# Second-layer bias moved from a VectorE add to a float32r matmul that opens the PSUM accumulation group

A Trainium2 kernel in raw Bass, reviewed for correctness before it was run.

## The reference

~~~python
import numpy as np
import jax
import jax.numpy as jnp
def _softmax(x, axis=-1):
    return jax.nn.softmax(x, axis=axis)
def _gelu(x):
    return jax.nn.gelu(x, approximate=True)
def _silu(x):
    return jax.nn.silu(x)
def _sigmoid(x):
    return jax.nn.sigmoid(x)
def _layernorm(x, axis=-1, eps=1e-05):
    m = jnp.mean(x, axis=axis, keepdims=True)
    v = jnp.var(x, axis=axis, keepdims=True)
    return (x - m) / jnp.sqrt(v + eps)
def _scatter_add(tgt, idx, src, axis=0):
    return tgt.at[idx].add(src)
def _segment_sum(src, seg, n):
    return jax.ops.segment_sum(src, seg, n)
kernel_name = 'mk_gnn_resnorm_d1_gnn_r8_304728'
def setup_inputs(seed: int=0):
    np.random.seed(seed)
    _w = jnp.asarray
    def _rec_inputs():
        import jax
        import jax.numpy as jnp
        _gk = jax.random.key(seed)
        x = -0.000202 + 1 * jax.random.normal(jax.random.fold_in(_gk, 1), (12500, 64), jnp.float32)
        src = jax.random.randint(jax.random.fold_in(_gk, 2), (400000,), 0, 12500, jnp.int32)
        dst = jax.random.randint(jax.random.fold_in(_gk, 3), (400000,), 0, 12500, jnp.int32)
        _o = jnp.argsort(dst, stable=True)
        src = src[_o]
        dst = dst[_o]
        edge_attr_16 = 0.000196303 + 1.00016 * jax.random.normal(jax.random.fold_in(_gk, 11), (400000, 16), jnp.float32)
        return (x, src, dst, edge_attr_16)
    x, src, dst, edge_attr_16 = _rec_inputs()
    def _L0_gnn_setup():
        import jax, jax.numpy as jnp
        import numpy as np
        N_NODES = 12500
        N_EDGES = 200000
        HIDDEN = 64
        EDGE_DIM = 16
        key = jax.random.key(seed)
        ks = jax.random.split(key, 9)
        x = jax.random.normal(ks[0], (N_NODES, HIDDEN), dtype=jnp.float32)
        edge_index = jax.random.randint(ks[1], (2, N_EDGES), 0, N_NODES, dtype=jnp.int32)
        edge_attr = jax.random.normal(ks[2], (N_EDGES, EDGE_DIM), dtype=jnp.float32)
        s1 = 1.0 / np.sqrt(HIDDEN * 2 + EDGE_DIM)
        s2 = 1.0 / np.sqrt(HIDDEN)
        s3 = 1.0 / np.sqrt(HIDDEN * 2)
        W1 = jax.random.uniform(ks[3], (HIDDEN * 2 + EDGE_DIM, HIDDEN), jnp.float32, -s1, s1)
        b1 = jax.random.uniform(ks[4], (HIDDEN,), jnp.float32, -s1, s1)
        W2 = jax.random.uniform(ks[5], (HIDDEN, HIDDEN), jnp.float32, -s2, s2)
        b2 = jax.random.uniform(ks[6], (HIDDEN,), jnp.float32, -s2, s2)
        W3 = jax.random.uniform(ks[7], (HIDDEN * 2, HIDDEN), jnp.float32, -s3, s3)
        b3 = jax.random.uniform(ks[8], (HIDDEN,), jnp.float32, -s3, s3)
        return {'x': x, 'edge_index': edge_index, 'edge_attr': edge_attr, 'W1': W1, 'b1': b1, 'W2': W2, 'b2': b2, 'W3': W3, 'b3': b3}
    _L0_gnn_all = _L0_gnn_setup()
    _L0_gnn_in = {k: v for k, v in _L0_gnn_all.items() if k in ('W1', 'b1', 'W2', 'b2', 'W3', 'b3')}
    del _L0_gnn_all
    return {'x': x, 'src': src, 'dst': dst, 'edge_attr_16': edge_attr_16, 'L0_gnn_W1': _L0_gnn_in['W1'], 'L0_gnn_b1': _L0_gnn_in['b1'], 'L0_gnn_W2': _L0_gnn_in['W2'], 'L0_gnn_b2': _L0_gnn_in['b2'], 'L0_gnn_W3': _L0_gnn_in['W3'], 'L0_gnn_b3': _L0_gnn_in['b3']}
def reference(x, src, dst, edge_attr_16, L0_gnn_W1, L0_gnn_b1, L0_gnn_W2, L0_gnn_b2, L0_gnn_W3, L0_gnn_b3):
    import jax
    import jax.numpy as jnp
    def _L0_gnn_ref(x, edge_index, edge_attr, W1, b1, W2, b2, W3, b3):
        import jax, jax.numpy as jnp
        import numpy as np
        N_NODES = 12500
        N_EDGES = 200000
        HIDDEN = 64
        EDGE_DIM = 16
        src, dst = (edge_index[0], edge_index[1])
        m_in = jnp.concatenate([x[src], x[dst], edge_attr], axis=-1)
        h = jax.nn.silu(m_in @ W1 + b1)
        messages = jax.nn.silu(h @ W2 + b2)
        agg = jax.ops.segment_sum(messages, dst, num_segments=x.shape[0])
        node_in = jnp.concatenate([x, agg], axis=-1)
        return jax.nn.silu(node_in @ W3 + b3)
    edge_index = jnp.stack([src, dst])
    x = _layernorm(x + _L0_gnn_ref(x, edge_index, edge_attr_16, L0_gnn_W1, L0_gnn_b1, L0_gnn_W2, L0_gnn_b2, L0_gnn_W3, L0_gnn_b3), axis=-1)
    return x
_drawn_inputs = setup_inputs
def setup_inputs(seed=0):
    import zlib
    import numpy as np
    out = dict(_drawn_inputs(seed))
    spreads = {}
    factors = {}
    for name, (base, spread) in spreads.items():
        noise = np.random.default_rng([zlib.crc32(name.encode()), seed]).standard_normal(out[name].shape)
        drawn = base * np.exp(spread * noise) if base else spread * noise
        out[name] = jnp.asarray(drawn.astype(out[name].dtype))
    for name, factor in factors.items():
        out[name] = (out[name] * factor).astype(out[name].dtype)
    return out
~~~

## The kernel before

This version passed the check below.

Parts that the change does not touch are left out, as marked.

~~~python
import concourse.bass as bass
import concourse.mybir as mybir
from contextlib import ExitStack
def gnn_layer(nc, x, src, dst, edge_attr, W1, b1, W2, b2, W3, b3, out):
    F32, I32, F32R = mybir.dt.float32, mybir.dt.int32, mybir.dt.float32r
    ALU, ACT, AX = mybir.AluOpType, mybir.ActivationFunctionType, mybir.AxisListType
    P = 128
    N, H = x.shape
    E, D = edge_attr.shape
    T = 8
    HT = T // 2
    G = P * T
    FULL = E // G
    TT = (E - FULL * G) // P
    assert 0 < TT < T and E == FULL * G + TT * P and 2 * H == P and T * D == P
    NG = FULL + 1
    WIN = P - H - D
    LASTW = N - WIN
    IOTA, KEYS = slice(WIN, 2 * WIN), slice(2 * WIN, 2 * WIN + P)
    UPD = slice(KEYS.stop, HT * P)
    OH, XS, EA = slice(0, WIN), slice(WIN, WIN + H), slice(WIN + H, P)
    NT = -(-N // P)
    NPAD = NT * P
    N0 = (NT - 1) * P
    NREM = N - N0
    EPS = 1e-5
    C = HT * P
    B = 24
    BODIES = FULL // B
    S = 12
    CH = 8
    RING = 3
    NW = 6
    LEAD = 4
    CHUNKS = FULL // CH
    assert B % S == 0 and B == CH * RING and B % NW == 0 and FULL - CHUNKS * CH < CH - 1 and FULL > BODIES * B
    LT = B * G * N // (E * P)
    LN = LT * P
    PER_GROUP = LN // B
    LOTS = BODIES - 1
    LAST_T = NT - LOTS * LT
    SETTLED = 4
    LOT_READ, LOT_SUM, LOT_SILU, LOT_MEAN, LOT_SQ, LOT_STD, LOT_NORM, LOT_STORE = 8, (9, 10), 12, 12, 13, 21, 22, 23
    LOT_LOAD = 2
    LH = LT // 2
    assert LN % B == 0 and LT % 2 == 0 and LAST_T == T and LT < T and SETTLED <= LOT_READ - 2
    QF = FULL // P
    QR = FULL - QF * P
    Q = QF + 1
    PER_BODY = 22
    PICKED = T - 1
    PARTS = 2
    ROW_SETS = 3
    HB = C // H
    ROUNDS = 2
    PICK_BANKS = 3
    PLACES = ROUNDS * HB
    SETS = -(-NT // PLACES)
    PIECES = [(r, c) for r in range(ROUNDS) for c in range(SETS) if c * PLACES + r * HB < NT]
    NP = len(PIECES)
    FIRST = 3
    ROW_MASK, PLACE_SHIFT = P - 1, (PLACES - 1).bit_length()
    PLACE_MASK = P * (PLACES - 1)
    SET_MASK = P * ((1 << (SETS - 1).bit_length()) - 1)
# ... lines 65 to 69 left out
    PICKS = 0
    while spot(ended(PICKS, ROUNDS - 1)) + LEAD + 1 < FULL:
        PICKS += 1
    BEGUN = [spot(n * NP) for n in range(PICKS)]
    TARGET = [spot(ended(n, ROUNDS - 1)) + LEAD + 1 for n in range(PICKS)]
    PICK_OF = {g: n for n, g in enumerate(TARGET)}
    assert len(set(BEGUN)) == len(PICK_OF) == PICKS and all(e - NP * (ROW_SETS - 1) < n * NP for n in range(PICKS)
                                                            for e in [ended(n, ROUNDS - 1)])
    KEYS_IN, ROWS_IN = ({b - back: n for n, b in enumerate(BEGUN)} for back in (2, 2))
    FIND_IN = {BEGUN[n] - 3: TARGET[n] // CH for n in range(PICKS) if n == 0 or TARGET[n - 1] // CH < TARGET[n] // CH}
    HALF_STEP = PER_BODY * NP // (2 * B)
# ... lines 81 to 83 left out
    READ_IN = {}
# ... lines 85 to 98 left out
    with ctx:
        def sb(name, shape, dt=F32):
            return ctx.enter_context(nc.sbuf_tensor(name, shape, dt))
        def pb(name, banks=()):
            return ctx.enter_context(nc.psum_tensor(name, [P, *banks, C], F32))
        def sem(name):
            return ctx.enter_context(nc.semaphore(name))
        node_d = nc.dram_tensor("node_terms", [NPAD, 2 * H], F32, kind="Internal").ap()
        sums = sb("sums", [P, NPAD])
        parts = sb("parts", [P, PARTS, NT, H], F32R)
        edge_in = sb("edge_in", [P, S, T, P])
        src_i = sb("src_i", [P, RING, CH, T], I32)
# ... lines 111 to 114 left out
        changes = [sums[:, Q * G + NT * H + i * G:Q * G + NT * H + (i + 1) * G] for i in range(2)]
        assert (Q + 2) * G + NT * H <= NPAD
        X_AT, X_END = Q * G, Q * G + NT * H
        X_MID = (X_AT + X_END) // 2
        CHECKED = 5 + 3 * (Q + 1)
        CASTS = 12
        ident = sb("ident", [P, P])
        iota = sb("iota", [P, P])
        ones = sb("ones", [P, P])
        zero_col = sb("zero_col", [P, 1])
        w_in = sb("w_in", [P, NW, H])
        w_dst = sb("w_dst", [P, H])
        w_node = sb("w_node", [P, 2, 2, H])
        b_node = sb("b_node", [P, 2, H])
        w2_bd = sb("w2_bd", [P, P])
        w3a = sb("w3a", [P, H])
        b1_col = sb("b1_col", [P, 1])
        b2_rep = sb("b2_rep", [P, H])
        base_bc = sb("base_bc", [P, Q * P])
        base_i = sb("base_i", [1, Q * P], I32)
        no_node = sb("no_node", [P, T], I32)
        hi = sb("hi", [P, Q])
        lo = sb("lo", [P, Q])
        base_g = sb("base_g", [P, Q])
        base_diag = sb("base_diag", [P, Q, P])
        early = sb("early", [P, Q])
        outside = sb("outside", [P, 2])
        outside_all = sb("outside_all", [2, 1])
        flags_i = sb("flags_i", [2, 1], I32)
        tail_dst = sb("tail_dst", [P, TT], I32)
        tail_ends = sb("tail_ends", [P, TT])
        ends = sb("ends", [P, Q + 1])
        ends_all = sb("ends_all", [P, 1])
        key_of = sb("key_of", [P, SETS])
        place_of = sb("place_of", [P, PLACES])
        find_i = sb("find_i", [P, 3, CH], I32)
        find_key = sb("find_key", [P, 2, CH], F32R)
# ... lines 152 to 158 left out
        h_T = sb("h_T", [P, C])
        msg = sb("msg", [P, HT, 2, H])
        beyond = sb("beyond", [P, 2, CH, T])
        every = sb("every", [P, H])
# ... lines 163 to 171 left out
        in_ps = pb("in_ps", (2,))
        z_ps = [pb("z_ps0"), pb("z_ps1")]
        z1_ps, z2_ps = z_ps
        agg_ps = pb("agg_ps")
        pick_ps = [pb(f"pick_ps{i}") for i in range(PICK_BANKS)]
# ... lines 177 to 181 left out
        s_x = sem("x_loaded")
        s_w = sem("weights_loaded")
        s_chk = sem("check_step")
        s_base = sem("base_spread")
# ... lines 186 to 192 left out
        s_noded = [sem("node_terms_stored0"), sem("node_terms_stored1")]
        s_clear = sem("sums_cleared")
        s_src = [sem(f"src_loaded{q}") for q in range(RING)]
        s_dst = [sem(f"dst_loaded{q}") for q in range(RING)]
        s_ea = [sem(f"ea_loaded{q}") for q in range(RING)]
        s_tail = sem("tail_src_loaded")
        s_tail_dst = sem("tail_dst_loaded")
        s_tail_ea = sem("tail_ea_loaded")
        s_win = [sem(f"window_loaded{w}") for w in range(NW)]
        s_xg = [sem(f"x_gathered{s}") for s in range(S)]
        s_eac = sem("ea_placed")
        s_rel = sem("dst_rel_made")
        s_oh = sem("onehot_made")
        s_in_T = sem("edge_in_transposed")
        s_in_c = sem("edge_in_copied")
        s_z1 = sem("z1_done")
        s_h = sem("h_done")
        s_z2 = sem("z2_done")
        s_biased = sem("z2_biased")
        s_msg = sem("messages_done")
        s_cut = sem("tail_cut")
        s_every = sem("tiles_summed")
        s_masked = sem("messages_masked")
        s_other = sem("second_node_summed")
        s_pair = sem("pair_made")
        s_agg = sem("window_summed")
        s_added = sem("window_added")
        s_find = sem("find_step")
        s_found = sem("keys_and_places_found")
        s_beyond = sem("beyond_made")
        s_cast = sem("x_cast")
        s_keys = sem("keys_spread")
        s_rowsT = sem("rows_T_made")
        s_round = sem("round_done")
        s_picked = sem("rows_picked")
        s_row = sem("picked_tile_made")
        a_clear = sem("any_cleared")
# ... lines 230 to 254 left out
        ANY = 2
        SRC, DST = 0, 1
        REST = CHUNKS * CH
# ... lines 258 to 270 left out
        BANKS = [(k, min(k + HT, NT)) for k in range(0, NT, HT)]
# ... lines 272 to 278 left out
        msg_all = msg[:, :, :, :].rearrange("p c a f -> p (c a f)")
        def done(k, v):
            return k * B + (v + 1)
        def ring(v):
# ... lines 283 to 286 left out
        def _(sp):
# ... lines 288 to 334 left out
            def store_lot(n, b):
                sp.wait_ge(lots.norm, n + 1)
                sp.dma_start(out[bass.ds(b * LN, LN), :].rearrange("(k p) f -> p k f", p=P), y[:, 0:LT, :]).then_inc(lots.out, 16)
            def body(k, with_lot=True, last=False):
                for u in range(B):
                    sp.wait_ge(s_z1, done(k, u))
                    load_window(k * B + (u + NW), u % NW)
                    if with_lot and u == LOT_LOAD:
# ... lines 343 to 401 left out
        def _(pool):
# ... lines 403 to 406 left out
            nc.gpsimd.iota(iota[:], pattern=[[1, P]], base=0, channel_multiplier=0,
                           allow_small_or_imprecise_dtypes=True).then_inc(s_const, 1)
            nc.gpsimd.iota(early[:], pattern=[[P * PER_GROUP, Q]], base=-PER_GROUP * SETTLED, channel_multiplier=PER_GROUP,
                           allow_small_or_imprecise_dtypes=True).then_inc(s_const, 1)
            nc.gpsimd.iota(key_of[:], pattern=[[P, SETS]], base=0, channel_multiplier=1,
                           allow_small_or_imprecise_dtypes=True).then_inc(s_const, 1)
            nc.gpsimd.iota(place_of[:], pattern=[[P, PLACES]], base=0, channel_multiplier=0,
                           allow_small_or_imprecise_dtypes=True).then_inc(s_const, 1)
            def gather(indices, to_slot, tiles, arrived):
                for t in range(tiles):
# ... lines 417 to 430 left out
            with pool.If(general == 0):
                def refill(k, v, tiles):
                    pool.wait_ge(s_in_T, done(k, v - S))
                    pool.nop(nofuse=True)
                    fill(k, v, tiles)
# ... lines 436 to 451 left out
        def _(act):
            act.wait_ge(s_zeroed, 2)
            loads = [(w_in[XS, w, :], W1[0:H, :]) for w in range(NW)]
            loads += [(w_in[EA, w, :], W1[2 * H:2 * H + D, :]) for w in range(NW)]
            loads += [(w_dst[XS, :], W1[H:2 * H, :])]
            for a in range(2):
                half = slice(a * H, a * H + H)
                loads += [(w_node[half, a, 0, :], W1[H:2 * H, :]), (w_node[half, a, 1, :], W3[0:H, :]),
                          (w3a[half, :], W3[H:2 * H, :]), (w2_bd[half, half], W2), (b1_col[half, :], column(b1))]
            loads += [(b2_rep[:, :], row(b2).to_broadcast([P, H])), (b_node[:, 1, :], row(b3).to_broadcast([P, H]))]
            assert len(loads) == n_weights
            for to, of in loads:
                act.dma_start(to, of).then_inc(s_w, 16)
            nc.scalar.activation(tables[:, :], zero_col[:, :], ACT.Silu, bias=zero_col[:, :])
            def cast(n):
                a, b = BANKS[n]
                nc.scalar.copy(parts[:, 0, a:b, :], xs[:, a:b, :]).then_inc(s_cast, 1)
            act.wait_ge(s_x, 16 * 2)
            for n in range(CASTS):
                cast(n)
            for n, (a, b) in enumerate(BANKS):
                act.wait_ge(s_xT, n + 1)
                if n >= 2:
                    act.wait_ge(s_node, n - 1)
                nc.scalar.copy(in_T[:, n % 2, 0:(b - a) * H], in_ps[:, n % 2, 0:(b - a) * H]).then_inc(s_xTc, 1)
                if n + CASTS < len(BANKS):
                    cast(n + CASTS)
                elif n == len(BANKS) - CASTS:
                    act.wait_ge(s_chk, CHECKED)
                    nc.scalar.copy(sums[:, 0:X_AT], zero_col[:, :].to_broadcast([P, X_AT]))
                elif n == len(BANKS) - CASTS + 4:
                    nc.scalar.copy(sums[:, X_END:NPAD], zero_col[:, :].to_broadcast([P, NPAD - X_END])).then_inc(s_clear, 1)
            act.wait_ge(s_split, len(BANKS))
            nc.scalar.copy(sums[:, X_AT:X_MID], zero_col[:, :].to_broadcast([P, X_MID - X_AT])).then_inc(s_clear, 1)
            def place_ea(k, v, tail=False):
                q, column_of = ring(v)
                act.wait_ge(s_ea[q], loaded(k, v))
                if tail:
                    act.wait_ge(s_tail_ea, 16)
                nc.scalar.copy(edge_in[:, v % S, :, EA],
                               ea[:, q, column_of, :].rearrange("p (t d) -> p t d", d=D)).then_inc(s_eac, 1)
            def copy_inputs(k, v):
                act.wait_ge(s_in_T, done(k, v))
                nc.scalar.copy(in_T[:, :, :], in_ps[:, :, :]).then_inc(s_in_c, 1)
            def first_silu(k, v):
                act.wait_ge(s_z1, done(k, v))
                nc.scalar.activation(h_T[:, :], z_ps[v % 2][:, :], ACT.Silu, bias=b1_col[:, :]).then_inc(s_h, 1)
            def second_silu(k, v):
                act.wait_ge(s_biased, done(k, v))
                nc.scalar.activation(z_ps[v % 2][:, :], z_ps[v % 2][:, :], ACT.Silu, bias=zero_col[:, :]).then_inc(s_msg, 1)
            act.wait_ge(s_flag, 1)
            general = act.value_load(flags_i[0:1, 0:1], min_val=0, max_val=1)
            late = act.value_load(flags_i[1:2, 0:1], min_val=0, max_val=1)
            def read_lot(n, b):
                nc.scalar.copy(lot_T[:, :], sums[:, bass.ds(b * LN, LN)]).then_inc(lots.read, 1)
            def update(of, n, m):
                act.wait_ge(of.summed, n * 2 + 2)
                nc.scalar.activation(term[:, 0:m, :], term[:, 0:m, :], ACT.Silu, bias=zero_col[:, :]).then_inc(of.upd, 1)
            def deviation(of, n, m):
                act.wait_ge(of.var, n + 1)
                nc.scalar.activation(rstd[:, 0:m], var[:, 0:m], ACT.Sqrt).then_inc(of.std, 1)
                nc.scalar.activation(tables[:, :], zero_col[:, :], ACT.Silu, bias=zero_col[:, :])
            def step(g):
                k, u = g // B, g % B
                with_lot = 0 < k < BODIES
                second_silu(0, g)
                first_silu(0, g + 1)
# ... lines 519 to 522 left out
                if with_lot and u == LOT_READ:
                    act.wait_ge(s_added, done(0, g - 2))
                    read_lot(k - 1, k - 1)
                if with_lot and u == LOT_SILU:
# ... lines 527 to 529 left out
            def redo(first):
                with act.Fori(0, LOTS) as b:
                    act.wait_ge(s_sums, 1)
                    read_lot(b + first, b)
                    update(lots, b + first, LT)
                    deviation(lots, b + first, LT)
            with act.If(general == 0):
                for g in range(LEAD):
                    place_ea(0, g)
# ... lines 539 to 546 left out
            with act.Else():
                def any_group(g, loaded_to, tiles):
                    act.wait_ge(a_load, loaded_to)
                    nc.scalar.copy(edge_in[:, SRC, 0:tiles, EA],
                                   ea[:, 0, 0, 0:tiles * D].rearrange("p (t d) -> p t d", d=D)).then_inc(a_eac, 1)
                    act.wait_ge(a_z1, g + 1)
                    nc.scalar.activation(h_T[:, :], z1_ps[:, :], ACT.Silu, bias=b1_col[:, :]).then_inc(a_h, 1)
                    act.wait_ge(a_biased, g + 1)
                    nc.scalar.activation(msg_all, msg_all, ACT.Silu, bias=zero_col[:, :]).then_inc(a_msg, 1)
                act.wait_ge(a_clear, 1)
                with act.Fori(0, FULL) as g:
                    any_group(g, g * 48 + 48, T)
# ... lines 559 to 563 left out
        def _(dve):
# ... lines 565 to 577 left out
            nc.vector.memset(no_node[:, :], -1)
            nc.vector.memset(ones[:, :], 1.0).then_inc(s_ones, 1)
            dve.wait_ge(s_ones, 1)
            nc.vector.memset(y[:, :, :], 0.0).then_inc(lots.out, 16)
# ... lines 582 to 600 left out
            step_of(nc.vector.tensor_tensor(early[:, :], early[:, :], hi[:, :], ALU.max))
            def most_changes(dst_of, n, to, out_of):
                rows = dst_of.shape[1]
                changed = to[:, 0:rows * (n - 1)].rearrange("p (r t) -> p r t", t=n - 1)
# ... lines 605 to 621 left out
            dve.wait_ge(s_x, 16 * 2)
            dve.wait_ge(s_w, 16 * n_weights)
            for n, (a, b) in enumerate(BANKS):
                first, second = (parts[:, i, a:b, :] for i in range(PARTS))
                dve.wait_ge(s_cast, n + 1)
                nc.vector.tensor_sub(second, xs[:, a:b, :], first).then_inc(s_split, 1)
# ... lines 628 to 630 left out
                nc.vector.tensor_add(staged[n % 2][:, 0:(b - a) * P].rearrange("p (k c) -> p k c", c=P),
                                     pick_ps[n % 2][:, 0:(b - a) * P].rearrange("p (k c) -> p k c", c=P),
                                     b_node[:, :, :].rearrange("p a f -> p (a f)").unsqueeze(1).to_broadcast([P, b - a, P])
                                     ).then_inc(s_nodec, 1)
            dve.wait_ge(s_split, len(BANKS))
            nc.vector.memset(sums[:, X_MID:X_END], 0.0).then_inc(s_clear, 1)
            def window_start(g):
                return dve.value_load(base_i[0:1, bass.ds(g, 1)], min_val=0, max_val=LASTW)
            def prepare(k, v, tail=False):
                q, column_of = ring(v)
                c = v // CH
                if column_of == 0:
                    n = FULL - REST + 1 if v == REST else CH
                    dve.wait_ge(s_dst[q], loaded(k, v))
                    if v == REST:
                        dve.wait_ge(s_tail_dst, 16 * 2)
                    nc.vector.tensor_tensor(dst_rel[:, c % 2, 0:n, :], dst_i[:, q, 0:n, :],
                                            base_bc[:, v:v + n].unsqueeze(2).to_broadcast([P, n, T]), ALU.subtract).then_inc(s_rel, 1)
                    dve.wait_ge(s_rel, c + 1)
                    nc.vector.tensor_tensor(beyond[:, c % 2, 0:n, :], dst_rel[:, c % 2, 0:n, :],
                                            dst_rel[:, c % 2, 0:n, 0:1].to_broadcast([P, n, T]), ALU.not_equal).then_inc(s_beyond, 1)
                nc.vector.tensor_tensor(
                    edge_in[:, v % S, :, OH], agg_ps[:, IOTA].unsqueeze(1).to_broadcast([P, T, WIN]),
                    dst_rel[:, c % 2, column_of, :].unsqueeze(2).to_broadcast([P, T, WIN]), ALU.is_equal).then_inc(s_oh, 1)
            def bias_z2():
                return nc.vector.tensor_add(msg[:, :, :, :].rearrange("p c a f -> p (c a) f"),
                                            z2_ps[:, :].rearrange("p (k f) -> p k f", f=H),
                                            b2_rep[:, :].unsqueeze(1).to_broadcast([P, T, H]))
            def add_bias(k, v):
                dve.wait_ge(s_z2, done(k, v))
                z2 = z_ps[v % 2][:, :].rearrange("p (k f) -> p k f", f=H)
                nc.vector.tensor_add(z2, z2, b2_rep[:, :].unsqueeze(1).to_broadcast([P, T, H])).then_inc(s_biased, 1)
            def pair_messages(k, v, tail=False):
                dve.wait_ge(s_msg, done(k, v))
                if tail:
                    for tile in range(TT, T):
                        at = tile % HT * P + tile // HT * H
                        ins = nc.vector.memset(z_ps[v % 2][:, at:at + H], 0.0)
                    ins.then_inc(s_cut, 1)
                    dve.wait_ge(s_cut, 1)
                nc.vector.tensor_reduce(every[:, :], z_ps[v % 2][:, :].rearrange("p (k f) -> p f k", f=H),
                                        AX.X, ALU.add).then_inc(s_every, 1)
                dve.wait_ge(s_every, done(k, v))
                dve.wait_ge(s_beyond, v // CH + 1)
                messages = z_ps[v % 2][:, :].rearrange("p (c a f) -> p c a f", a=2, f=H)
                nc.vector.tensor_mul(messages, messages,
                                     beyond[:, v // CH % 2, v % CH, :].rearrange("p (a c) -> p c a", a=2).unsqueeze(3).to_broadcast([P, HT, 2, H])
                                     ).then_inc(s_masked, 1)
                dve.wait_ge(s_masked, done(k, v))
                nc.vector.tensor_reduce(pair[:, v % 2, 1, :], z_ps[v % 2][:, :].rearrange("p (k f) -> p f k", f=H),
                                        AX.X, ALU.add).then_inc(s_other, 1)
                dve.wait_ge(s_other, done(k, v))
                nc.vector.tensor_sub(pair[:, v % 2, 0, :], every[:, :], pair[:, v % 2, 1, :]).then_inc(s_pair, 1)
            def add_messages(k, v):
                at = window_start(k * B + v)
                if v == 0:
                    dve.wait_ge(s_clear, 3)
                dve.wait_ge(s_agg, done(k, v))
                window = sums[:, bass.ds(at, WIN)]
                nc.vector.tensor_add(window, window, agg_ps[:, OH]).then_inc(s_added, 1)
            def find_rows(c):
# ... lines 692 to 702 left out
                for r in range(ROUNDS):
                    nc.vector.tensor_tensor(hot_place[r][:, c % 2, :, :],
                                            place_of[:, r * HB:r * HB + HB].unsqueeze(1).to_broadcast([P, CH, HB]),
                                            find_place[:, :].unsqueeze(2).to_broadcast([P, CH, HB]), ALU.is_equal)
            def make_rows(n):
                dve.wait_ge(s_keys, n + 1)
                nc.vector.tensor_tensor(rows_T[:, n % ROW_SETS, :, :], agg_ps[:, KEYS].unsqueeze(1).to_broadcast([P, SETS, P]),
                                        key_of[:, :].unsqueeze(2).to_broadcast([P, SETS, P]), ALU.is_equal).then_inc(s_rowsT, 1)
            def pick(n, r):
                at = n * ROUNDS + r
# ... lines 713 to 719 left out
                else:
                    dve.wait_ge(s_picked, at)
                    dve.nop(nofuse=True)
                    nc.vector.copy_predicated(kept[:, :, :], hot, rows).then_inc(s_picked, 1)
                    dve.wait_ge(s_picked, at + 1)
# ... lines 725 to 739 left out
            def squares(of, n, m):
                dve.wait_ge(of.tot, n + 1)
                nc.vector.scalar_tensor_tensor(out=y[:, 0:m, :], in0=total[:, 0:m].unsqueeze(2).to_broadcast([P, m, H]),
                                               scalar=-1.0 / H, in1=y[:, 0:m, :], op0=ALU.mult, op1=ALU.add).then_inc(of.cen, 1)
                dve.wait_ge(of.cen, n + 1)
                nc.vector.tensor_mul(term[:, 0:m, :], y[:, 0:m, :], y[:, 0:m, :]).then_inc(of.sq, 1)
            def variance(of, n, m):
                dve.wait_ge(of.sq, n + 1)
                nc.vector.tensor_reduce(var[:, 0:m], term[:, 0:m, :], AX.X, ALU.add).then_inc(of.sqr, 1)
                dve.wait_ge(of.sqr, n + 1)
                nc.vector.tensor_scalar(var[:, 0:m], var[:, 0:m], 1.0 / H, EPS, ALU.mult, ALU.add).then_inc(of.var, 1)
            def normalise(of, n, m):
                dve.wait_ge(of.std, n + 1)
                nc.vector.reciprocal(rstd[:, 0:m], rstd[:, 0:m]).then_inc(of.rstd, 1)
                dve.wait_ge(of.rstd, n + 1)
                nc.vector.tensor_mul(y[:, 0:m, :], y[:, 0:m, :],
                                     rstd[:, 0:m].unsqueeze(2).to_broadcast([P, m, H])).then_inc(of.norm, 1)
            def step(g):
                k, u = g // B, g % B
                with_lot = 0 < k < BODIES
                for n, r in READ_IN.get(g, ()):
                    if ended_by(g, n, r):
                        pick(n, r)
                add_bias(0, g + 1)
                pair_messages(0, g + 1, tail=g + 1 == FULL)
                for n, r in READ_IN.get(g, ()):
                    if not ended_by(g, n, r):
                        pick(n, r)
                if g in FIND_IN:
                    find_rows(FIND_IN[g])
                dve.wait_ge(s_agg, done(0, g))
                if g + LEAD <= FULL:
                    prepare(0, g + LEAD, tail=g + LEAD == FULL)
                if g in ROWS_IN:
                    make_rows(ROWS_IN[g])
                if with_lot and u in LOT_SUM:
                    half = LOT_SUM.index(u)
                    add_term(lots, k - 1, half * LH, half * LH + LH, agg_ps[:, UPD.start:UPD.start + LH * H],
                             k * 2 - 1 + half, 1)
                if 0 < (g + 1) // B < BODIES and (g + 1) % B == LOT_READ:
                    dve.wait_ge(lots.read, (g + 1) // B)
                add_messages(0, g)
                if with_lot and u == LOT_MEAN:
                    mean(lots, k - 1, LT, k * 16)
                if with_lot and u == LOT_SQ:
                    squares(lots, k - 1, LT)
                if with_lot and u == LOT_SQ + 1:
                    variance(lots, k - 1, LT)
                if with_lot and u == LOT_NORM:
                    normalise(lots, k - 1, LT)
            def redo(first):
                with dve.Fori(0, LOTS) as b:
                    add_term(lots, b + first, 0, LT, pick_ps[0][:, 0:LT * H], b * 2 + (first * 2 + 2), 2)
                    mean(lots, b + first, LT, (b + first) * 16 + 16)
                    squares(lots, b + first, LT)
                    variance(lots, b + first, LT)
                    normalise(lots, b + first, LT)
            with dve.If(general == 0):
                for g in range(LEAD):
                    if g >= 2:
                        dve.wait_ge(s_oh, g - 1)
                    prepare(0, g)
                add_bias(0, 0)
                pair_messages(0, 0)
                for g in range(FULL):
                    step(g)
                add_messages(0, FULL)
                dve.wait_ge(s_added, NG)
                nc.vector.memset(done_mark[:, :], 0.0).then_inc(s_sums, 1)
                with dve.If(late == 1):
                    redo(LOTS)
            with dve.Else():
                any_tiles = edge_in[:, ANY, :, :]
                def any_group(g, loaded_to, tiles):
                    if tiles < T:
                        dve.wait_ge(a_rel, FULL * (NT + 1))
                        nc.vector.memset(dst_rel[:, 0, 0, tiles:T], -1.0)
                    dve.wait_ge(a_load, loaded_to)
                    nc.vector.tensor_copy(dst_rel[:, 0, 0, 0:tiles], dst_i[:, 0, 0, 0:tiles]).then_inc(a_rel, 1)
                    for ends in (SRC, DST):
                        dve.wait_ge(a_T, g * 2 + (ends + 1))
# ... lines 821 to 824 left out
                    with dve.Fori(0, NT) as k:
                        dve.wait_ge(a_rel, g * (NT + 1) + k + 1)
                        nc.vector.tensor_tensor(
                            any_tiles, iota[:, :].unsqueeze(1).to_broadcast([P, T, P]),
                            dst_rel[:, 0, 0, :].unsqueeze(2).to_broadcast([P, T, P]), ALU.is_equal).then_inc(a_oh, 1)
                        dve.wait_ge(a_oh, g * NT + k + 1)
                        nc.vector.tensor_scalar(dst_rel[:, 0, 0, :], dst_rel[:, 0, 0, :], float(-P), None,
# ... lines 832 to 851 left out
        def _(pe):
            pe.wait_ge(s_ident, 2)
            pe.wait_ge(s_chk, 2)
            nc.tensor.matmul(z1_ps[:, 0:Q * P], ones[:, :], base_diag[:, :, :].rearrange("p q c -> p (q c)"),
                             start=True, stop=True).then_inc(s_base, 1)
            pe.wait_ge(s_chk, CHECKED + 3)
            nc.tensor.transpose(z2_ps[0:2, 0:P], outside[:, :], ident[:, :]).then_inc(s_out_T, 1)
            pe.wait_ge(s_x, 16 * 2)
            pe.wait_ge(s_w, 16 * n_weights)
            for n in range(len(BANKS) + 1):
                if n < len(BANKS):
# ... lines 863 to 865 left out
                    for j in range((b - a) // 2):
                        last = nc.tensor.transpose(in_ps[:, n % 2, j * P:(j + 1) * P],
                                                   xs[:, a + 2 * j:a + 2 * j + 2, :].rearrange("p k f -> p (k f)"), ident[:, :])
                    last.then_inc(s_xT, 1)
                if n:
# ... lines 871 to 874 left out
                    for j in range((b - a) // 2):
                        last = nc.tensor.matmul(pick_ps[(n - 1) % 2][:, j * 2 * P:(j + 1) * 2 * P],
                                                in_T[:, (n - 1) % 2, j * P:(j + 1) * P],
                                                w_node[:, :, :, :].rearrange("p a b f -> p (a b f)"), start=True, stop=True)
                    last.then_inc(s_node, 1)
            pe.wait_ge(s_nodec, len(BANKS))
            pe.wait_ge(s_flag, 1)
            def transpose_tiles(s):
                for t in range(T):
                    last = nc.tensor.transpose(in_ps[:, t // HT, t % HT * P:(t % HT + 1) * P],
                                               edge_in[:, s, t, :], ident[:, :])
                return last
            def transpose_inputs(k, v):
                pe.wait_ge(s_oh, done(k, v))
                pe.wait_ge(s_eac, done(k, v))
                pe.wait_ge(s_xg[v % S], rows_landed(k, v))
                if picked(k * B + v):
                    pe.wait_ge(s_row, PICK_OF[k * B + v] + 1)
                transpose_tiles(v % S).then_inc(s_in_T, 1)
            def first_layer(k, v):
                pe.wait_ge(s_win[v % NW], k * (16 * (B // NW)) + 16 * (v // NW + 1))
                pe.wait_ge(s_in_c, done(k, v))
                if v >= 2:
                    wait_for_pair(k, v - 2)
                nc.tensor.matmul(z_ps[v % 2][0:H, :], w_in[:, v % NW, :], in_T[:, 0, :], start=True, stop=True)
                nc.tensor.matmul(z_ps[v % 2][H:P, :], w_in[:, v % NW, :], in_T[:, 1, :], start=True, stop=True).then_inc(s_z1, 1)
            def by_edges(to):
                for c in range(HT):
                    last = nc.tensor.matmul(to[:, c * P:(c + 1) * P], h_T[:, c * P:(c + 1) * P], w2_bd[:, :],
                                            start=True, stop=True)
                return last
            def second_layer(k, v):
                pe.wait_ge(s_h, done(k, v))
                by_edges(z_ps[v % 2]).then_inc(s_z2, 1)
            def spread_keys(n):
                c = TARGET[n] // CH
                pe.wait_ge(s_found, (c - TARGET[0] // CH) * 2 + 2)
                nc.tensor.matmul(agg_ps[:, KEYS], find_key[:, c % 2, TARGET[n] % CH:TARGET[n] % CH + 1].to_broadcast([P, P]),
                                 ident_r[:, :], start=True, stop=True).then_inc(s_keys, 1)
            def wait_for_pair(k, v):
                pe.wait_ge(s_pair, done(k, v))
            def sum_messages(k, v, tail=False):
                for i, tile in ((0, 0), (1, TT - 1 if tail else T - 1)):
                    last = nc.tensor.matmul(agg_ps[i * H:(i + 1) * H, OH], pair[:, v % 2, i, :], edge_in[:, v % S, tile, OH],
                                            start=True, stop=True)
                last.then_inc(s_agg, 1)
            def pick_piece(n, piece):
                r, c = PIECES[piece]
                at = n * ROUNDS + r
                a = c * PLACES + r * HB
                b = min(NT, a + HB)
                if piece == 0:
# ... lines 927 to 929 left out
                done_with = (r, c + 1) not in PIECES
                for j in range(PARTS):
                    last = nc.tensor.matmul(pick_ps[at % PICK_BANKS][:, 0:(b - a) * H], rows_T[:, n % ROW_SETS, c, :],
                                            parts[:, j, a:b, :].rearrange("p k f -> p (k f)"),
                                            start=(c == 0 and j == 0), stop=(done_with and j == PARTS - 1))
                if done_with:
                    last.then_inc(s_round, 1)
# ... lines 937 to 942 left out
            def update(of, ps, lot, m, by):
                for t in range(m):
                    last = nc.tensor.matmul(ps[:, t * H:(t + 1) * H], lot[:, t * P:(t + 1) * P], w3a[:, :],
                                            start=True, stop=True)
                last.then_inc(of.z3, by)
            def sum_up(g):
                k, u = g // B, g % B
                wait_for_pair(0, g)
                if g:
                    pe.wait_ge(s_added, done(0, g - 1))
                if g in KEYS_IN:
                    spread_keys(KEYS_IN[g])
# ... lines 955 to 984 left out
            with pe.Else():
                def any_group(g, gathered):
# ... lines 987 to 995 left out
                    pe.wait_ge(a_h, g + 1)
                    by_edges(z2_ps).then_inc(a_z2, 1)
                    pe.wait_ge(a_msg, g + 1)
                    pe.nop(nofuse=True)
# ... lines 1000 to 1011 left out
_INS = ["x", "src", "dst", "edge_attr_16", "L0_gnn_W1", "L0_gnn_b1", "L0_gnn_W2", "L0_gnn_b2", "L0_gnn_W3", "L0_gnn_b3"]
def kernel(**inputs):
# ... lines 1014 to 1019 left out
    for name in _INS:
        a = _np.ascontiguousarray(inputs[name])
        arrays[f"in_{name}_dram"] = a
        args.append(nc.dram_tensor(f"in_{name}_dram", a.shape, _mybir.dt.from_np(a.dtype), kind="ExternalInput").ap())
    out = nc.dram_tensor("out_0_dram", inputs["x"].shape, _mybir.dt.float32, kind="ExternalOutput").ap()
# ... lines 1025 to 1028 left out
~~~

## The change

The change takes the per-group bias add of the message MLP's second layer off VectorE. `b2` is split once into a float32r high part and a float32r remainder on two partitions. A two-row matmul against ones then writes the bias over the whole `z_ps` bank, and the four `by_edges` matmuls accumulate onto it. ScalarE's second SiLU can then wait directly on `s_z2`, which shortens the chain between engines for every group.

~~~diff
--- before.py
+++ after.py
@@ -129,8 +129,11 @@
         w2_bd = sb("w2_bd", [P, P])
         w3a = sb("w3a", [P, H])
         b1_col = sb("b1_col", [P, 1])
         b2_rep = sb("b2_rep", [P, H])
+        b2_hi = sb("b2_hi", [PARTS, H], F32R)
+        b2_parts = sb("b2_parts", [PARTS, H], F32R)
+        ones_r = sb("ones_r", [PARTS, P], F32R)
         base_bc = sb("base_bc", [P, Q * P])
         base_i = sb("base_i", [1, Q * P], I32)
         no_node = sb("no_node", [P, T], I32)
         hi = sb("hi", [P, Q])
@@ -207,9 +210,9 @@
         s_in_c = sem("edge_in_copied")
         s_z1 = sem("z1_done")
         s_h = sem("h_done")
         s_z2 = sem("z2_done")
-        s_biased = sem("z2_biased")
+        s_bias = sem("bias_parts_made")
         s_msg = sem("messages_done")
         s_cut = sem("tail_cut")
         s_every = sem("tiles_summed")
         s_masked = sem("messages_masked")
@@ -496,9 +499,9 @@
             def first_silu(k, v):
                 act.wait_ge(s_z1, done(k, v))
                 nc.scalar.activation(h_T[:, :], z_ps[v % 2][:, :], ACT.Silu, bias=b1_col[:, :]).then_inc(s_h, 1)
             def second_silu(k, v):
-                act.wait_ge(s_biased, done(k, v))
+                act.wait_ge(s_z2, done(k, v))
                 nc.scalar.activation(z_ps[v % 2][:, :], z_ps[v % 2][:, :], ACT.Silu, bias=zero_col[:, :]).then_inc(s_msg, 1)
             act.wait_ge(s_flag, 1)
             general = act.value_load(flags_i[0:1, 0:1], min_val=0, max_val=1)
             late = act.value_load(flags_i[1:2, 0:1], min_val=0, max_val=1)
@@ -655,12 +658,16 @@
             def bias_z2():
                 return nc.vector.tensor_add(msg[:, :, :, :].rearrange("p c a f -> p (c a) f"),
                                             z2_ps[:, :].rearrange("p (k f) -> p k f", f=H),
                                             b2_rep[:, :].unsqueeze(1).to_broadcast([P, T, H]))
-            def add_bias(k, v):
-                dve.wait_ge(s_z2, done(k, v))
-                z2 = z_ps[v % 2][:, :].rearrange("p (k f) -> p k f", f=H)
-                nc.vector.tensor_add(z2, z2, b2_rep[:, :].unsqueeze(1).to_broadcast([P, T, H])).then_inc(s_biased, 1)
+            def split_bias():
+                dve.wait_ge(s_w, 16 * n_weights)
+                nc.vector.tensor_copy(ones_r[:, :], ones[0:PARTS, :])
+                nc.vector.tensor_copy(b2_hi[:, :], b2_rep[0:PARTS, :]).then_inc(s_bias, 1)
+                dve.wait_ge(s_bias, 1)
+                nc.vector.tensor_sub(b2_parts[:, :], b2_rep[0:PARTS, :], b2_hi[:, :]).then_inc(s_bias, 1)
+                dve.wait_ge(s_bias, 2)
+                nc.vector.tensor_copy(b2_parts[0:1, :], b2_hi[0:1, :]).then_inc(s_bias, 1)
             def pair_messages(k, v, tail=False):
                 dve.wait_ge(s_msg, done(k, v))
                 if tail:
                     for tile in range(TT, T):
@@ -759,9 +766,8 @@
                 with_lot = 0 < k < BODIES
                 for n, r in READ_IN.get(g, ()):
                     if ended_by(g, n, r):
                         pick(n, r)
-                add_bias(0, g + 1)
                 pair_messages(0, g + 1, tail=g + 1 == FULL)
                 for n, r in READ_IN.get(g, ()):
                     if not ended_by(g, n, r):
                         pick(n, r)
@@ -798,9 +804,9 @@
                 for g in range(LEAD):
                     if g >= 2:
                         dve.wait_ge(s_oh, g - 1)
                     prepare(0, g)
-                add_bias(0, 0)
+                split_bias()
                 pair_messages(0, 0)
                 for g in range(FULL):
                     step(g)
                 add_messages(0, FULL)
@@ -897,16 +903,20 @@
                 if v >= 2:
                     wait_for_pair(k, v - 2)
                 nc.tensor.matmul(z_ps[v % 2][0:H, :], w_in[:, v % NW, :], in_T[:, 0, :], start=True, stop=True)
                 nc.tensor.matmul(z_ps[v % 2][H:P, :], w_in[:, v % NW, :], in_T[:, 1, :], start=True, stop=True).then_inc(s_z1, 1)
-            def by_edges(to):
+            def by_edges(to, start=True):
                 for c in range(HT):
                     last = nc.tensor.matmul(to[:, c * P:(c + 1) * P], h_T[:, c * P:(c + 1) * P], w2_bd[:, :],
-                                            start=True, stop=True)
+                                            start=start, stop=start or c == HT - 1)
                 return last
             def second_layer(k, v):
                 pe.wait_ge(s_h, done(k, v))
-                by_edges(z_ps[v % 2]).then_inc(s_z2, 1)
+                if v == 0:
+                    pe.wait_ge(s_bias, 3)
+                nc.tensor.matmul(z_ps[v % 2][:, :], ones_r[:, :], b2_parts[:, :].unsqueeze(1).to_broadcast([PARTS, T, H]),
+                                 start=True, stop=False)
+                by_edges(z_ps[v % 2], start=False).then_inc(s_z2, 1)
             def spread_keys(n):
                 c = TARGET[n] // CH
                 pe.wait_ge(s_found, (c - TARGET[0] // CH) * 2 + 2)
                 nc.tensor.matmul(agg_ps[:, KEYS], find_key[:, c % 2, TARGET[n] % CH:TARGET[n] % CH + 1].to_broadcast([P, P]),
~~~

## The check

The check is the build for the chip, then a run in the instruction-level simulator with its race detector on. The run must end, and the outputs must be finite and agree with the reference within bounds. The ways it can end:

A. it passes
B. a data race: two accesses to the same memory (SBUF, PSUM or DRAM) that nothing orders, a PSUM bank conflict among them
C. a semaphore race: a wait that different increments can meet, or an increment or clear that is not ordered with a wait and can change what the wait sees
D. deadlock or hang: instructions wait on each other for ever, whether the build finds the cycle, the simulator stops, or the run times out
E. NaN or inf turns up in an output or on the way
F. wrong values: finite, but they differ from the reference by more than the check allows
G. a read of memory that was never written or still holds another tile's data, or an access out of bounds
H. the build refuses the kernel: no space, an operand or instruction that the hardware rules do not allow, or a check of the builder such as low-precision accumulation
I. the chip stops the program with an error

## The review, before the run

**Accumulation in `z_ps[v % 2]`.** The bank is 512 fp32 columns, and the bias matmul writes all of it on 128 partitions with `start=True, stop=False`. By the Trainium skill's PSUM page, this clears the bank's written bits and sets them for every column. The four `start=False` matmuls at `c * P` therefore add, and none overwrites. No other group opens in that bank before `stop` at `c == HT - 1`. `pick_piece` already closes a 512-column group with a narrower last piece: 98 node tiles leave 2 tiles, or 128 columns, in the last set. Stopping on part of the region is therefore established. The general path calls `by_edges(z2_ps)` with the default, so `stop=start or ...` stays true.

**Layout.** `by_edges` writes columns as (c, a, f). The broadcast `[PARTS, T, H]` flattens to k*64+f with k = 2c+a, so each 64-column block gets `b2`. Rows 0 and 1 of `b2_rep` both hold `b2`. Row 0 of `b2_parts` becomes the high part and row 1 the remainder, and ones sum them.

**Ordering of the new operands.**
- `s_bias` is incremented three times, all by VectorE, and is waited on at 1, 2 and 3.
- The wait at 1 covers the read of `b2_hi`. The wait at 2 covers the overwrite of row 0.
- PE waits for 3 at `v == 0`, and later groups follow in PE order.
- The `ones_r` copy has no increment of its own, but an incrementing instruction follows it on the same in-order engine. ScalarE's clear of `sums[:, 0:X_AT]` relies on the same arrangement.
- `ones` is covered by the earlier `s_ones` wait, and `b2_rep` by `s_w`.

**Reuse of `z_ps`.**
- `second_layer` waits for `s_h` before the bias matmul, so `first_silu` has finished reading the bank.
- `first_layer` waits for pair v-2, so VectorE's last access to the bank is over.
- `second_silu` waits for `s_z2`, which the last of the four matmuls raises.
- `pair_messages` waits for `s_msg`, which implies `s_z2`. VectorE therefore loses no order with `add_bias` gone.

**Order that ScalarE lost.** ScalarE no longer learns VectorE's progress from `s_biased`.
- `h_T` is rewritten by `first_silu(g+1)` after `second_silu(g)` waited for `s_z2`, so PE has read it.
- `read_lot` has its own wait on `s_added`. VectorE holds the next add with `lots.read`.
- `update` waits for `summed`, and `deviation` waits for `var`. VectorE issues the work behind those increments after the previous lot's `normalise`.
- None of these leaned on the removed semaphore.

**Deadlock.** Before `split_bias`, VectorE only runs four `prepare` calls, which need loads and its own `s_rel` and `s_oh`. PE can wait at group 0 safely. For the rest of the run the change only removes waits. `read_lot` at g needs the add of g-2, while VectorE holds only the add of g-1 for it, so there is no cycle.

**Numerics.** Two float32r parts keep nearly all of fp32's mantissa, and the products with one are exact. `parts` already uses this split.

**Build.**
- The float32r operands are all written by instructions with float32r outputs.
- A stride-0 stationary operand already exists in `spread_keys`.
- The new tensors cost 256 + 256 + 512 bytes per partition, 1 KiB in all. The large tensors (`sums`, `parts`, `edge_in`) take about 146 KiB. `ea` and the row masks add more, so space is not generous, and the omitted allocations prevent an exact total.
- `s_biased` has no remaining use in the code shown.

**Least trusted place.** `b2_parts[:, :].unsqueeze(1).to_broadcast([PARTS, T, H])` is a three-dimensional moving operand against a flat `z_ps[v % 2][:, :]`. Every other matmul shown uses two-dimensional operands. A builder that compares shapes rather than element counts would refuse it. The counts agree at 8·64 = 512, which also meets the limit for one matmul.

Chances: A 0.83, B 0.03, C 0.01, D 0.01, E 0.01, F 0.02, G 0.01, H 0.07, I 0.01.

Forecast: A

## The result

The version failed with a data race.

~~~text
RaceCondition: Single-core race (core 0)
WRITE(every) without proper synchronization with prior op READ(every) which is DVE instruction #114, but this WRITE is only synchronized with DVE instructions through #113.
Prior Instruction I-19369 : DVE TensorTensor wait:S[second_node_summed]>=1 out=[dt.float32@pair_set:[[256, 128], [1, 64]]] in=[dt.float32@every_set:[[64, 128], [1, 64]], dt.float32@pair_set+64:[[256, 128], [1, 64]]] op=AluOpType.subtract  update:S[pair_made]++1
Current Instruction I-19371 : DVE TensorReduce wait:S[messages_done]>=2 out=[dt.float32@every_set:[[64, 128], [1, 64]]] in=[dt.float32@z_ps1_set:[[512, 128], [1, 64], [64, 8]]] op=AluOpType.add axis=AxisListType.X  update:S[tiles_summed]++1
~~~

## The repair

A later version passed the same check. Against the failing version:

~~~diff
--- before.py
+++ after.py
@@ -669,18 +669,20 @@
                 nc.vector.tensor_copy(b2_parts[0:1, :], b2_hi[0:1, :]).then_inc(s_bias, 1)
             def pair_messages(k, v, tail=False):
                 dve.wait_ge(s_msg, done(k, v))
                 if tail:
                     for tile in range(TT, T):
                         at = tile % HT * P + tile // HT * H
                         ins = nc.vector.memset(z_ps[v % 2][:, at:at + H], 0.0)
                     ins.then_inc(s_cut, 1)
                     dve.wait_ge(s_cut, 1)
+                if v:
+                    dve.wait_ge(s_pair, done(k, v - 1))
                 nc.vector.tensor_reduce(every[:, :], z_ps[v % 2][:, :].rearrange("p (k f) -> p f k", f=H),
                                         AX.X, ALU.add).then_inc(s_every, 1)
                 dve.wait_ge(s_every, done(k, v))
                 dve.wait_ge(s_beyond, v // CH + 1)
                 messages = z_ps[v % 2][:, :].rearrange("p (c a f) -> p c a f", a=2, f=H)
                 nc.vector.tensor_mul(messages, messages,
                                      beyond[:, v // CH % 2, v % CH, :].rearrange("p (a c) -> p c a", a=2).unsqueeze(3).to_broadcast([P, HT, 2, H])
                                      ).then_inc(s_masked, 1)
                 dve.wait_ge(s_masked, done(k, v))
~~~

## Why

The faulty access is the reuse of `every`, a single buffer: `every = sb("every", [P, H])` has no `v % 2` index, although `pair` and `z_ps` do. In each call of `pair_messages`, the first `tensor_reduce` writes `every[:, :]`. The last instruction, `nc.vector.tensor_sub(pair[:, v % 2, 0, :], every[:, :], pair[:, v % 2, 1, :]).then_inc(s_pair, 1)`, reads it. The next call writes it again, so that write must be ordered after this read.

The semaphore values in the message give the trips. The reader waits for `second_node_summed` at 1, which is `done(0, 0)`, so it is the subtraction of `pair_messages(0, 0)`. The writer waits for `messages_done` at 2, which is `done(0, 1)`, and reads `z_ps1`, so it is the first reduce of `pair_messages(0, 1)` in `step(0)`.

Before the change, `add_bias(0, g + 1)` stood between these two on VectorE. Its add came after the subtraction in engine order and incremented `s_biased`. ScalarE's `second_silu` waited on `s_biased` and then raised `s_msg`. The reduce waited on `s_msg`. Seeing `s_msg` at 2 therefore showed that a VectorE instruction later than the subtraction had finished, and the subtraction with it. The order was real, but no line stated it.

The change deletes that add and makes `second_silu` wait on `s_z2`. The path to the reduce now runs PE, ScalarE, VectorE. PE's `first_layer` waits for a pair only `if v >= 2`, and then for `v - 2`. For the second group, by the report, nothing on that path depends on the subtraction of the first.

The remaining evidence VectorE has is its own wait on `s_other`, raised by the second reduce. That reduce stands directly before the subtraction. This fits the tool's count: the subtraction is #114, and the write is synchronized "only … through #113".

The repair adds `if v:` and `dve.wait_ge(s_pair, done(k, v - 1))` before the reduce that writes `every`. The subtraction itself raises `s_pair`, so the wait is met exactly when the read is over. All shown calls pass `k` as 0 and let `v` run on, so only the first use of the buffer, which has no earlier reader, skips the wait. The increment comes from an earlier instruction of the same engine, so the wait cannot form a cycle.

This orders the two accesses and does not merely quiet the checker. The later version passed. No line of the repair is unrelated to the fault, and the bias matmul, `split_bias` and the `by_edges` flags stay as they were.

The evidence does not settle how many later trips were also exposed. Some would have been covered: when `prepare` starts a new chunk, its wait on `s_rel` is met by an instruction that follows the subtraction of that step. For the others it depends on the step's further VectorE waits, such as those in `squares` and `variance`, and on the PE loop order, which is left out.

## On a chip

Nothing shown measures this case, a VectorE write after a VectorE read of the same buffer, so harm on a chip is not established. The Trainium skill's page "VectorE: DVE Perf Modes" reports stale data for an unordered same-engine read after write. The skill's PSUM page says that VectorE's queue is strict FIFO, under which an earlier read overtaken by a later write looks unlikely. The failure shown is the checker's objection, and the kernel had no stated order to rely on.

## The review in hindsight

The review forecast a pass. The step that went wrong reads: "`pair_messages` waits for `s_msg`, which implies `s_z2`. VectorE therefore loses no order with `add_bias` gone." It checked only what VectorE needs from PE and ScalarE on `z_ps`. It assumed without checking that VectorE needed nothing from itself through `s_biased`.

The section on lost order examined ScalarE alone: `h_T`, `read_lot`, `update` and `deviation`. The scratch buffers of `pair_messages` were never listed, and the buffer `every` is not mentioned in the review.

The code showed the gap. `every` is declared `[P, H]` with one copy, its last reader increments only `s_pair`, and no `dve.wait_ge(s_pair, ...)` exists in the printed VectorE code. Following `s_msg` back through `s_z2` to `second_layer` and `first_layer` on PE gives a pair wait only for `v - 2`; where `sum_up`'s own pair wait stands in PE's order is left out.

The review had already used the needed rule. For `ones_r` it noted that "an incrementing instruction follows it on the same in-order engine". The deleted bias add did the same service for the read of `every`.

The place marked as least trusted, the three-dimensional moving operand, was accepted: the failing version built and ran into the race detector, and the repaired version passed with that line unchanged.

## What to carry to other kernels

When an instruction that increments a semaphore is deleted or moved to another engine, list what its completion proved about the earlier instructions of its own engine, not only the data it produced. A round trip through other engines can be the sole order between two instructions of one engine. For each scratch buffer with a single copy, name each reader, on whatever engine, and the wait that puts the next write after it. The Bass race check here wanted that wait even though both accesses were on VectorE.
